# A change to a kernel

A Trainium2 kernel in raw Bass. Each change is traced through the code before it is run; then its result is given, and at the end why.

## The inputs

The reference program's inputs, by name, type and shape:

~~~text
x: float32 [32, 112, 256]
ctx_768: float32 [32, 375, 192]
L0_xattn_Wq: float32 [256, 1024]
L0_xattn_Wkv: float32 [192, 2048]
L0_xattn_Wproj: float32 [1024, 256]
L0_xattn_bproj: float32 [256]
L0_ffn_gate_w: float32 [256, 8]
L0_ffn_gate_up_w: float32 [8, 256, 1024]
L0_ffn_down_w: float32 [8, 512, 256]
~~~

## The kernel

This version passes the check below. Parts that the changes do not touch are left out, as marked.

~~~python
from contextlib import ExitStack
import numpy as np
import concourse.bass as bass
from concourse import mybir
from concourse.alu_op_type import AluOpType as ALU
F32 = mybir.dt.float32
F32R = mybir.dt.float32r
BF16 = mybir.dt.bfloat16
I32 = mybir.dt.int32
U32 = mybir.dt.uint32
ACT = mybir.ActivationFunctionType
AX = mybir.AxisListType
B, LQ, C = 32, 112, 256
LKV, CTX = 375, 192
H, DK = 16, 64
HD = H * DK
P = 128
NP = B // 2
KT, KR = 3, LKV // 3
LKE = LKV + 1
NJ = HD // P
HB = H // 2
CT = CTX - P
EPS = 1e-5
SCALE = DK ** -0.5
E, FF = 8, 512
TOK = B * LQ
CAP = TOK // P * P
assert CAP == TOK
STRIDE = CAP + P
NT = (2 * TOK + E * (P - 1)) // P
assert NT % 4 == 3
IDLE = NT - 2 * TOK // P
FJ = FF // P
def ahead(odd, step):
    out = []
    if step == 0 and odd:
        out += [("xT", 0), ("xT", 1)]
    if step % 2 == 1:
        out.append(("K", step // 2))
        if odd:
            out.append(("q", step // 2))
    if step in (2, 4, 6):
        out.append(("V", (1, step // 2 - 1)))
    if step in (10, 12, 14):
        out.append(("V", (0, step // 2 - 5)))
    if step == 8:
        out += [("yT", 0), ("yT", 1)]
    return [(odd, step, kind, a) for kind, a in out]
PAIR = [it for odd in (0, 1) for s in range(H) for it in ahead(odd, s)]
START = [(1, -1, "yT", 0), (1, -1, "yT", 1)] + [
    it for s in range(H) for it in ahead(1, s) if not (it[2] == "V" and it[3][0] == 1)]
LAST = [it for it in PAIR if it[2] not in ("q", "xT", "yT") and not (it[0] and it[2] == "K")
        and not (it[0] and it[2] == "V" and it[3][0] == 0)]
def n_split(items):
    return sum(it[2] != "V" for it in items)
class Ahead:
    def __init__(self, i):
        self.items = START if i is None else LAST if isinstance(i, int) and i == NP - 1 else PAIR
        k = 0 if i is None else i
        base = 0 if i is None else 1
        self.first = i is None
        self.n0 = base * len(START) + k * len(PAIR)
        self.split0 = base * n_split(START) + k * n_split(PAIR)
        self.v0 = base * (len(START) - n_split(START)) + k * (len(PAIR) - n_split(PAIR))
        self.bank0 = base * len(START) % 2
    def at(self, odd, step):
        return [k for k, it in enumerate(self.items) if it[0] == odd and it[1] == step]
    def find(self, odd, kind, a):
        return [k for k, it in enumerate(self.items) if (it[0], it[2], it[3]) == (odd, kind, a)][0]
    def bank(self, k):
        return (self.bank0 + k) % 2
    def made(self, k):
        return self.n0 + k + 1
    def split(self, k):
        return self.split0 + n_split(self.items[:k + 1])
    def values(self, k):
        return self.v0 + k + 1 - n_split(self.items[:k + 1])
    def split_in_pair_before(self, odd, kind, a):
        k = [n for n, it in enumerate(PAIR) if (it[0], it[2], it[3]) == (odd, kind, a)][0]
        return self.split0 - n_split(PAIR[k + 1:])
    def values_in_pair_before(self, odd, kind, a):
        k = [n for n, it in enumerate(PAIR) if (it[0], it[2], it[3]) == (odd, kind, a)][0]
        return self.v0 - (len(PAIR[k + 1:]) - n_split(PAIR[k + 1:]))
def known(v):
    return isinstance(v, int)
def there(v, end):
    return not known(v) or 0 <= v < end
def over_pairs(eng, body, first=1, end=NP - 1, tail=True):
    for i in range(first):
        body(i)
    with eng.Fori(first, end) as i:
        body(i)
    for i in range(end, NP):
        body(i)
    if tail:
        body(NP)
def over_tiles(body_of, eng):
    body_of(0)
    with eng.Fori(1, NT // 4) as i:
        body_of(i)
    body_of(NT // 4)
def row_at(t, b):
    return t[:, b, :] if known(b) else t[:, bass.ds(b, 1), :].rearrange("p o k -> p (o k)")
def dram_at(t, b):
    return t[b] if known(b) else t[bass.ds(b, 1)].rearrange("o q c -> (o q) c")
def attention_and_experts(nc, x, ctx_in, Wq, Wkv, Wproj, bproj, gate_w, gate_up_w, down_w, out):
    x2_dram = nc.dram_tensor("x2_scratch", [B, LQ, C], F32).ap()
    bins = nc.dram_tensor("bins", [E * STRIDE + IDLE * P, C], F32).ap()
    y_dram = nc.dram_tensor("expert_rows", [NT * P, C], F32).ap()
    with ExitStack() as stack:
        base = (nc.sbuf_base + 63) // 64 * 64
        size = (nc.sbuf_usable_end - base) // 64 * 64 - 64
        stack.enter_context(nc.sbuf_tensor("arena", [P, size // 4], F32))
        place = {"at": base + 64}
        def sb(name, shape, dt):
            bytes_ = int(np.prod(shape[1:])) * (2 if dt == BF16 else 4)
            t = nc.alloc_sbuf_tensor_at(name, shape, dt, offset=place["at"])
            place["at"] += (bytes_ + 31) // 32 * 32
            assert place["at"] <= base + size, name
            return t
        def sem(name):
            return stack.enter_context(nc.semaphore(name))
        ident = sb("ident", [P, P], F32)
        before = sb("before", [LQ, LQ], BF16)
# ... lines 126 to 143 left out
        shared_from = place["at"]
        WqH = sb("WqH", [P, 2, HD], F32R)
        WqL = sb("WqL", [P, 2, HD], F32R)
        WkvH = sb("WkvH", [P, 2 * HD], F32R)
        WkvL = sb("WkvL", [P, 2 * HD], F32R)
        WkvT = sb("WkvT", [P, 2 * HD], F32R)
        WkvU = sb("WkvU", [CT, 2 * HD], F32R)
        WpH = sb("WpH", [P, NJ, C], F32R)
        WpL = sb("WpL", [P, NJ, C], F32R)
        gw = sb("gw", [P, 2, E], F32)
        bias = sb("bias", [LQ, C], F32)
        y_sb = sb("y_sb", [KR, 2, KT, 2 * P], F32)
        yA_h = sb("yA_h", [P, 2, LKE], F32R)
        yA_l = sb("yA_l", [P, 2, LKE], F32R)
        yB = sb("yB", [P, 2, LKE], F32R)
        K_h = sb("K_h", [P, NJ, LKE], F32R)
        K_l = sb("K_l", [P, NJ, LKE], F32R)
        q_h = sb("q_h", [P, NJ, 2 * LQ], F32R)
        q_l = sb("q_l", [P, NJ, 2 * LQ], F32R)
        V = sb("V", [KR, KT, HD], F32)
        prob = sb("prob", [LQ, 2, LKV], F32)
        probT = sb("probT", [KR, 2, KT * LQ], F32)
        neg_max = sb("neg_max", [LQ, 2], F32)
        row_sum = sb("row_sum", [LQ, 2, HB], F32)
        inv_sum = sb("inv_sum", [LQ, HB], F32)
        O_sb = sb("O_sb", [LQ, HD], F32)
        OT_h = sb("OT_h", [P, NJ, LQ], F32R)
        OT_l = sb("OT_l", [P, NJ, LQ], F32R)
        x_sb = sb("x_sb", [LQ, 2, C], F32)
        xn = sb("xn", [LQ, 2, C], F32)
        xT_h = sb("xT_h", [P, 2, 2 * LQ], F32R)
        xT_l = sb("xT_l", [P, 2, 2 * LQ], F32R)
        stat1 = sb("stat1", [LQ, 2, 6], F32)
        mv1 = sb("mv1", [LQ, 2, 2], F32)
        std1 = sb("std1", [LQ, 2, 2], F32)
# ... lines 179 to 232 left out
        first_tile = sb("first_tile", [LQ, 2 * B], F32)
        banks = [stack.enter_context(nc.psum_tensor(f"bank{k}", [P, 512], F32)) for k in range(8)]
        S_ps, PT_ps, A_ps, O_ps, C_ps = banks[0:2], banks[2:4], banks[4:6], banks[6], banks[7]
        gate_ps, up_ps, hT_ps, hidT_ps = banks[0:2], banks[2:4], banks[4], banks[5]
        down_ps = banks[6:8]
        raw_in = [sem(f"raw_in{k}") for k in range(2)]
        small_in = sem("small_in")
        consts = sem("consts")
        passed = sem("passed")
        w_hi, w_lo = sem("w_hi"), sem("w_lo")
        y_in = [sem(f"y_in{k}") for k in range(2)]
        x_in = sem("x_in")
        xres_in = [sem(f"xres_in{k}") for k in range(2)]
        made = sem("made")
        hi_done, lo_done = sem("hi_done"), sem("lo_done")
        v_done = sem("v_done")
        scores_made, max_done, exp_done = sem("scores_made"), sem("max_done"), sem("exp_done")
        probT_made = sem("probT_made")
        probT_even, probT_odd = sem("probT_even"), sem("probT_odd")
        pv_made = sem("pv_made")
        inv_done, O_done = sem("inv_done"), sem("O_done")
        OT_made, OT_hi, OT_lo = sem("OT_made"), sem("OT_hi"), sem("OT_lo")
        proj_made, x2_done, x2_out = sem("proj_made"), sem("x2_done"), [sem("x2_out0"), sem("x2_out1")]
        st1, ag1, eps1, rs1, xn_done = sem("st1"), sem("ag1"), sem("eps1"), sem("rs1"), sem("xn_done")
        xb_done = sem("xb_done")
        st2, ag2, eps2, rs2, hn_done = sem("st2"), sem("ag2"), sem("eps2"), sem("rs2"), sem("hn_done")
        hnT_made, hnT_done = sem("hnT_made"), sem("hnT_done")
        logits_made, top_neg, gates_done = sem("logits_made"), sem("top_neg"), sem("gates_done")
        top_done, topi_done, topf_done = sem("top_done"), sem("topi_done"), sem("topf_done")
        onehot_done, chosen_done = sem("onehot_done"), sem("chosen_done")
        counts_made, binat_done, running_done = sem("counts_made"), sem("binat_done"), sem("running_done")
# ... lines 264 to 266 left out
        scattered = [sem("scattered0"), sem("scattered1")]
# ... lines 268 to 282 left out
        N_CONSTS = 18
        N_PLAN = 18
        block = stack.enter_context(nc.Block())
        @block.sync
        def _(sp):
            def load_y(b, slot):
                rows = ctx_in[b:b + 1] if known(b) else ctx_in[bass.ds(b, 1)]
                rows = rows.rearrange("o (k p) c -> p (o k) c", p=KR)
                sp.dma_start(y_sb[:, slot, :, 0:CTX], rows).then_inc(y_in[slot], 16)
                sp.dma_start(y_sb[:, slot, :, CTX:2 * P], rows[:, :, P:CTX]).then_inc(y_in[slot], 16)
            def load_x(pair):
                rows = x[bass.ds(2 * pair, 2)] if not known(pair) else x[2 * pair:2 * pair + 2]
                sp.dma_start(x_sb[:], rows.rearrange("b q c -> q b c")).then_inc(x_in, 16)
            sp.sem_inc(x2_out[1], 16)
            load_y(0, 0)
# ... lines 298 to 312 left out
            load_x(1)
            sp.wait_ge(made, a.made([k for k, it in enumerate(START) if it[2:] == ("yT", 1)][1]))
            load_y(3, 1)
            sp.wait_ge(consts, 1)
            for k in range(IDLE):
                r = E * STRIDE + k * P
                sp.dma_start(bins[r:r + P, :], zero[:]).then_inc(idle_out, 16)
            def pair(i):
                a = Ahead(i)
                if known(i) and i == NP - 2:
# ... lines 323 to 327 left out
                for odd in (0, 1):
# ... lines 329 to 336 left out
                    if not known(i) or i + 2 < NP:
                        sp.wait_ge(made, a.made(a.find(odd, "yT", 1)))
                        load_y(b + 4, odd)
                    if odd and (not known(i) or i + 2 < NP):
# ... lines 341 to 345 left out
            sp.wait_ge(gates_done, B)
            sp.wait_ge(x2_out[0], 16 * NP)
            sp.wait_ge(x2_out[1], 16 * NP + 16)
            sp.wait_ge(scattered[0], 32 * NP)
            sp.wait_ge(scattered[1], 32 * NP)
            sp.wait_ge(pads_out, 16 * E)
            sp.wait_ge(idle_out, 16 * IDLE)
            def load_rows(t, slot):
                r = sp.value_load(tile_row[0:1, t:t + 1] if known(t) else tile_row[0:1, bass.ds(t, 1)],
                                  min_val=0, max_val=E * STRIDE + (IDLE - 1) * P)
                sp.dma_start(h_in[:, slot, :], bins[bass.ds(r, P), :]).then_inc(h_in_ld[slot], 16)
            def load_x2(b, slot):
                sp.dma_start(g_x[:, slot, :], dram_at(x2_dram, b)).then_inc(gx_in[slot], 16)
# ... lines 359 to 362 left out
            def four_tiles(i):
                for k in range(4):
                    t = 4 * i + k
                    if there(t + 3, NT):
                        if not known(t) or t >= 1:
                            sp.wait_ge(hT_made, t)
                        load_rows(t + 3, (k + 3) % 4)
                    if there(t - 1, NT):
                        sp.wait_ge(y_done, t)
                        rows = y_dram[(t - 1) * P:t * P, :] if known(t) else y_dram[bass.ds(t * P - P, P), :]
                        sp.dma_start(rows, y_out[:, (k + 1) % 2, :]).then_inc(y_store[(k + 1) % 2], 16)
            over_tiles(four_tiles, sp)
            def last_four(i):
                for k in range(4):
                    b = 4 * i + k
                    sp.wait_ge(gout_done, b + 1)
                    sp.dma_start(dram_at(out, b), g_out[:, k, :]).then_inc(out_store[k], 16)
                    if not known(i) or i < B // 4 - 1:
                        load_x2(b + 4, k)
# ... lines 382 to 387 left out
        def _(pool):
# ... lines 389 to 396 left out
            for t in (yA_h, yA_l, yB):
                pool.memset(t[:, :, LKV:LKE].bitcast(F32), 0.0).then_inc(consts, 1)
            pool.iota(iota_e[:], [[1, E]], base=0, channel_multiplier=0,
                      allow_small_or_imprecise_dtypes=True).then_inc(consts, 1)
            pool.iota(iota_tile[:], [[P, CAP // P]], base=0, channel_multiplier=0,
                      allow_small_or_imprecise_dtypes=True).then_inc(consts, 1)
            pool.iota(iota_t[:], [[1, NT]], base=0, channel_multiplier=0,
                      allow_small_or_imprecise_dtypes=True).then_inc(consts, 1)
            pool.iota(iota_p[:], [[STRIDE, E]], base=0, channel_multiplier=1,
                      allow_small_or_imprecise_dtypes=True).then_inc(consts, 1)
            pool.wait_ge(consts, N_CONSTS - 3)
            pool.affine_select(out=ident[:], in_=ident[:], compare_op=ALU.not_equal, fill=1.0, base=0,
# ... lines 409 to 411 left out
            pool.affine_select(out=le_mask[:], in_=le_mask[:], compare_op=ALU.is_ge, fill=0.0, base=0,
                               pattern=[[1, E], [-1, E]], channel_multiplier=0).then_inc(consts, 1)
            def norm_x(pair):
                pool.wait_ge(ag1, 2 * pair + 2)
                pool.sem_inc(passed, 1)
                pool.tensor_scalar(std1[:, :, 0], mv1[:, :, 1], EPS, None, ALU.add).then_inc(eps1, 1)
                pool.wait_ge(eps1, pair + 1)
                pool.tensor_tensor(std1[:, :, 1], std1[:, :, 0], minus_half[:, 0:2], ALU.pow).then_inc(rs1, 1)
                if not known(pair) or pair > 0:
                    a = Ahead(pair - 2 if not known(pair) or pair > 1 else None)
                    pool.wait_ge(made, a.made(a.find(1, "xT", 1)))
                pool.wait_ge(rs1, pair + 1)
                pool.sem_inc(passed, 1)
                for r in range(2):
                    pool.tensor_scalar(xn[:, r, :], x_sb[:, r, :], mv1[:, r, 0:1], std1[:, r, 1:2],
                                       ALU.subtract, ALU.mult).then_inc(xn_done, 1)
            norm_x(0)
            def scatter(b, slot):
                pool.wait_ge(row_done, b + 1)
                pool.sem_inc(passed, 1)
                for k in range(2):
                    pool.indirect_dma_start(bins, bass.IndirectOffsetOnAxis(ap=bin_row[:, slot, k:k + 1], axis=0),
                                            hn[:, slot, :], None).then_inc(scattered[slot], 16)
            def split_expert(e):
                pool.wait_ge(wgu_raw[e], 16)
                pool.tensor_copy(Wgu[:, e, 0], Wgu[:, e, 1].bitcast(F32)).then_inc(wgu_hi, 1)
                pool.wait_ge(wgu_hi, e + 1)
                pool.tensor_tensor(Wgu[:, e, 1], Wgu[:, e, 1].bitcast(F32), Wgu[:, e, 0].bitcast(F32),
                                   ALU.subtract).then_inc(wgu_lo, 1)
            def pair(i):
                for odd in (0, 1):
                    b = 2 * i + odd
                    if there(b, B):
# ... lines 445 to 452 left out
                    if there(b - 1, B):
                        pool.wait_ge(ag2, b)
                        pool.sem_inc(passed, 1)
                        pool.tensor_scalar(std2[:, 0:1], mv2[:, 1:2], EPS, None, ALU.add).then_inc(eps2, 1)
                        pool.wait_ge(eps2, b)
                        pool.tensor_tensor(std2[:, 1:2], std2[:, 0:1], minus_half[:, 0:1], ALU.pow).then_inc(rs2, 1)
                        if not known(b) or b >= 3:
                            pool.wait_ge(scattered[1 - odd], 32 * (i - 1 + odd))
                        pool.wait_ge(rs2, b)
                        pool.sem_inc(passed, 1)
                        pool.tensor_scalar(hn[:, 1 - odd, :], x2[:, 1 - odd, :], mv2[:, 0:1], std2[:, 1:2],
                                           ALU.subtract, ALU.mult).then_inc(hn_done, 1)
                    if not odd and (not known(i) or i + 1 < NP):
                        norm_x(i + 1)
                    if known(i) and i == NP - 1 and not odd:
                        split_expert(0)
            over_pairs(pool, pair, 2)
            pool.wait_ge(plan, 1)
            for e in range(E):
                pool.indirect_dma_start(bins, bass.IndirectOffsetOnAxis(ap=pad_row[:, e:e + 1], axis=0),
                                        zero[:], None).then_inc(pads_out, 16)
            for e in range(1, E):
                split_expert(e)
            for k in range(2):
                pool.wait_ge(y_store[k], 16 * ((NT + 1 - k) // 2))
            def last_four(i):
                for s in range(4):
                    b = 4 * i + s
                    if not known(i) or i > 0:
                        pool.wait_ge(g_in[s], 32 * i)
                        pool.wait_ge(gout_done, b - 3)
                    pool.tensor_copy(row_now[:, s, :], row_at(row_of, b)).then_inc(row_ready, 1)
                    pool.wait_ge(row_ready, b + 1)
                    pool.sem_inc(passed, 1)
                    for k in range(2):
                        pool.indirect_dma_start(g_rows[:, s, k, :], None, y_dram,
                                                bass.IndirectOffsetOnAxis(ap=row_now[:, s, k:k + 1], axis=0)).then_inc(g_in[s], 16)
            last_four(0)
            with pool.Fori(1, B // 4) as i:
                last_four(i)
        @block.scalar
        def _(act):
            def hi_of_weight(dst, slot, loads, scale=1.0):
                act.wait_ge(raw_in[slot], 16 * loads)
                nc.scalar.mul(dst, raw[:, slot, :], scale).then_inc(w_hi, 1)
            def evacuate(a, k):
                odd, step, kind, arg = a.items[k]
                src = A_ps[a.bank(k)]
                act.wait_ge(made, a.made(k))
                if kind == "V":
                    half, t = arg
                    nc.scalar.copy(V[:, t, half * 512:half * 512 + 512], src[0:KR, :]).then_inc(v_done, 1)
                elif kind == "K":
                    nc.scalar.copy(K_h[:, arg, :], src[:, 0:LKE]).then_inc(hi_done, 1)
                elif kind == "q":
                    nc.scalar.copy(q_h[:, arg, :], src[:, 0:2 * LQ]).then_inc(hi_done, 1)
                elif kind == "yT":
                    slot = 0 if step < 0 else odd
                    dst = (yA_h if arg == 0 else yB)[:, slot, 0:LKV]
                    nc.scalar.copy(dst, src[:, 0:LKV]).then_inc(hi_done, 1)
                else:
                    nc.scalar.copy(xT_h[:, :, arg * LQ:arg * LQ + LQ],
                                   src[:, 0:2 * LQ].rearrange("p (k q) -> p k q", k=2)).then_inc(hi_done, 1)
            a = Ahead(None)
            evacuate(a, 0)
            evacuate(a, 1)
            hi_of_weight(WkvH[:], 0, 1)
            hi_of_weight(WkvT[:], 1, 2)
            evacuate(a, 2)
            evacuate(a, 3)
            hi_of_weight(WqH[:].rearrange("p k n -> p (k n)"), 0, 2, SCALE)
            for k in range(4, len(a.items)):
                evacuate(a, k)
            hi_of_weight(WpH[:].rearrange("p k n -> p (k n)"), 1, 3)
            def pair(i):
                a = Ahead(i) if there(i, NP) else None
                for odd in (0, 1):
                    b = 2 * i + odd
                    for s in range(H):
                        g = H * b + s
                        if there(g, B * H):
                            act.wait_ge(max_done, g + 1)
                            if not known(g) or g >= 2:
                                act.wait_ge(probT_made, g - 1)
                            nc.scalar.activation(prob[:, s % 2, :], S_ps[s % 2][0:LQ, 0:LKV], ACT.Exp,
                                                 bias=neg_max[:, s % 2:s % 2 + 1],
                                                 accum_out=row_sum[:, s // HB, s % HB:s % HB + 1]).then_inc(exp_done, 1)
                        items = a.at(odd, s) if a else []
                        for k in items[:1]:
                            evacuate(a, k)
                        if s % 2 == 1 and there(g - 1, B * H):
                            act.wait_ge(probT_made, g)
                            if not known(g) or g >= 3:
                                act.wait_ge(pv_made, g - 2)
                            nc.scalar.copy(probT[:, 0, :], PT_ps[0][0:KR, 0:KT * LQ]).then_inc(probT_even, 1)
                        if s in (3, 11) and there(b - (s == 3), B):
                            half = s == 3
                            n = 2 * (b - half) + half
                            act.wait_ge(OT_made, n + 1)
                            nc.scalar.copy(OT_h[:, 4 * half:4 * half + 4, :].rearrange("p j q -> p (j q)"),
                                           C_ps[:, 0:4 * LQ]).then_inc(OT_hi, 1)
                        for k in items[1:]:
                            evacuate(a, k)
                        if s == 13 and there(b - 1, B):
                            act.wait_ge(top_neg, b)
                            nc.scalar.activation(gates[:], C_ps[0:LQ, 0:E], ACT.Exp,
                                                 bias=neg_top[:, 0:1]).then_inc(gates_done, 1)
            over_pairs(act, pair)
            act.wait_ge(plan, N_PLAN)
            act.wait_ge(counts_made, B)
            act.wait_ge(x2_out[0], 16 * NP)
            act.wait_ge(x2_out[1], 16 * NP + 16)
            act.wait_ge(scattered[0], 32 * NP)
            act.wait_ge(scattered[1], 32 * NP)
            act.wait_ge(h_in_ld[2], 16)
            act.dma_start(Wd[:, 0:early].rearrange("p e k n -> p (e k) n"),
                          down_w[0:early].rearrange("e (k p) n -> p (e k) n", p=P)).then_inc(wd_in, 16)
            for e in range(1, E):
                act.dma_start(Wgu[:, e, 1].bitcast(F32),
                              gate_up_w[e].rearrange("(k p) n -> p k n", p=P)).then_inc(wgu_raw[e], 16)
            def hi_of_rows(t, slot):
                act.wait_ge(hT_made, t + 1)
                nc.scalar.copy(hT_h[:, slot].rearrange("p k n -> p (k n)"), hT_ps[:, 0:2 * P]).then_inc(hT_hi, 1)
            hi_of_rows(0, 0)
            def four_tiles(i):
                for k in range(4):
                    t = 4 * i + k
                    if there(t, NT):
                        act.wait_ge(gate_made, t + 1)
                        if not known(t) or t >= 1:
                            act.wait_ge(hid_done, t)
                        nc.scalar.activation(silu[:], gate_ps[k % 2][:], ACT.Silu).then_inc(silu_done, 1)
                    if there(t + 1, NT):
                        hi_of_rows(t + 1, (k + 1) % 2)
                    if there(t - 1, NT):
                        act.wait_ge(down_made, t)
                        if not known(t) or t >= 3:
                            act.wait_ge(y_store[(k + 1) % 2], 16 * (2 * i + (k - 1) // 2))
                        nc.scalar.copy(y_out[:, (k + 1) % 2, :], down_ps[(k + 1) % 2][:, 0:C]).then_inc(y_done, 1)
            over_tiles(four_tiles, act)
        @block.vector
        def _(dve):
            def norm_x(pair):
                dve.wait_ge(x_in, 16 * (pair + 1))
                if not known(pair) or pair > 0:
                    dve.wait_ge(xn_done, 2 * pair)
                for r in range(2):
                    nc.vector.bn_stats(stat1[:, r, :], x_sb[:, r, :]).then_inc(st1, 1)
                for r in range(2):
                    dve.wait_ge(st1, 2 * pair + 1 + r)
                    dve.sem_inc(passed, 1)
                    nc.vector.bn_aggr(mv1[:, r, :], stat1[:, r, :]).then_inc(ag1, 1)
            def low_part(a, k):
                odd, step, kind, arg = a.items[k]
                if kind == "V":
                    return
                src = A_ps[a.bank(k)]
                dve.wait_ge(hi_done, a.split(k))
                if kind == "K":
                    lo, ps, hi = K_l[:, arg, :], src[:, 0:LKE], K_h[:, arg, :]
                elif kind == "q":
                    lo, ps, hi = q_l[:, arg, :], src[:, 0:2 * LQ], q_h[:, arg, :]
                elif kind == "yT":
                    slot = 0 if step < 0 else odd
                    if arg == 0:
                        lo, ps, hi = yA_l[:, slot, 0:LKV], src[:, 0:LKV], yA_h[:, slot, 0:LKV]
                    else:
                        lo, ps, hi = yB[CT:P, slot, 0:LKV], src[CT:P, 0:LKV], yB[CT:P, slot, 0:LKV]
                else:
                    lo, hi = xT_l[:, :, arg * LQ:arg * LQ + LQ], xT_h[:, :, arg * LQ:arg * LQ + LQ]
                    ps = src[:, 0:2 * LQ].rearrange("p (k q) -> p k q", k=2)
                nc.vector.tensor_tensor(lo, ps, hi.bitcast(F32), ALU.subtract).then_inc(lo_done, 1)
            a = Ahead(None)
            low_part(a, 0)
            low_part(a, 1)
            norm_x(0)
            dve.wait_ge(w_hi, 1)
            nc.vector.tensor_tensor(WkvL[:], raw[:, 0, :], WkvH[:].bitcast(F32), ALU.subtract).then_inc(w_lo, 1)
            dve.wait_ge(w_hi, 2)
            nc.vector.tensor_tensor(WkvU[:], raw[0:CT, 1, :], WkvT[0:CT, :].bitcast(F32), ALU.subtract).then_inc(w_lo, 1)
            low_part(a, 2)
            low_part(a, 3)
            dve.wait_ge(w_hi, 3)
            nc.vector.scalar_tensor_tensor(WqL[:].rearrange("p k n -> p (k n)"), raw[:, 0, :], SCALE,
                                           WqH[:].rearrange("p k n -> p (k n)").bitcast(F32),
                                           ALU.mult, ALU.subtract).then_inc(w_lo, 1)
            for k in range(4, len(a.items)):
                low_part(a, k)
            dve.wait_ge(w_hi, 4)
            nc.vector.tensor_tensor(WpL[:].rearrange("p k n -> p (k n)"), raw[:, 1, :],
                                    WpH[:].rearrange("p k n -> p (k n)").bitcast(F32), ALU.subtract).then_inc(w_lo, 1)
            def invert_sums(n, k):
                dve.wait_ge(exp_done, HB * n + HB)
                nc.vector.reciprocal(inv_sum[:], row_sum[:, k, :]).then_inc(inv_done, 1)
            def normalise(n, k):
                dve.wait_ge(inv_done, n + 1)
                dve.wait_ge(pv_made, HB * n + HB)
                nc.vector.tensor_tensor(O_sb[:, k * 512:k * 512 + 512].rearrange("p (h d) -> p h d", h=HB),
                                        O_ps[0:LQ, :].rearrange("p (h d) -> p h d", h=HB),
                                        inv_sum[:].unsqueeze(2).to_broadcast([LQ, HB, DK]),
                                        ALU.mult).then_inc(O_done, 1)
            def residual(i, b, slot):
                dve.wait_ge(proj_made, b + 1)
                dve.wait_ge(xb_done, b + 1)
                if not known(b) or b >= 2:
                    dve.wait_ge(x2_out[slot], 16 * i)
                nc.vector.tensor_tensor(x2[:, slot, :], C_ps[0:LQ, 0:C], x_bias[:, slot, :], ALU.add).then_inc(x2_done, 1)
                dve.wait_ge(x2_done, b + 1)
                nc.vector.bn_stats(stat2[:], x2[:, slot, :]).then_inc(st2, 1)
                dve.wait_ge(st2, b + 1)
                dve.sem_inc(passed, 1)
                nc.vector.bn_aggr(mv2[:], stat2[:]).then_inc(ag2, 1)
            def choose(b):
                dve.wait_ge(gates_done, b + 1)
                dve.sem_inc(passed, 1)
                nc.vector.max(top[:], gates[:]).then_inc(top_done, 1)
                dve.wait_ge(top_done, b + 1)
                dve.sem_inc(passed, 1)
                nc.vector.max_index(top_i[:], top[:], gates[:]).then_inc(topi_done, 1)
            def mark(b):
# ... lines 673 to 683 left out
                dve.wait_ge(tinv_done, b + 1)
                nc.vector.tensor_scalar(row_at(share, b), top[:, 0:2], inv_top[:, 0:1], None, ALU.mult).then_inc(kept, 1)
            def assign(b, slot):
                dve.wait_ge(counts_made, b + 1)
# ... lines 688 to 698 left out
                nc.vector.tensor_copy(row_at(choice, b), top_f[:]).then_inc(kept, 1)
            def pair(i):
                a = Ahead(i) if there(i, NP) else None
                for odd in (0, 1):
                    b = 2 * i + odd
                    for s in range(H):
# ... lines 705 to 709 left out
                        if there(g, B * H):
                            dve.wait_ge(scores_made, g + 1)
                            nc.vector.tensor_reduce(neg_max[:, s % 2:s % 2 + 1], S_ps[s % 2][0:LQ, 0:LKV],
                                                    AX.X, ALU.max, negate=True).then_inc(max_done, 1)
                        items = a.at(odd, s) if a else []
                        for k in items[:1]:
# ... lines 716 to 721 left out
                        if s in (3, 11) and there(b - (s == 3), B):
                            half = int(s == 3)
                            dve.wait_ge(OT_hi, 2 * (b - half) + half + 1)
                            nc.vector.tensor_tensor(OT_l[:, 4 * half:4 * half + 4, :].rearrange("p j q -> p (j q)"),
                                                    C_ps[:, 0:4 * LQ],
                                                    OT_h[:, 4 * half:4 * half + 4, :].rearrange("p j q -> p (j q)").bitcast(F32),
                                                    ALU.subtract).then_inc(OT_lo, 1)
                        if s == 1 and there(b - 2, B):
                            assign(b - 2, odd)
# ... lines 731 to 737 left out
                        if there(b - 1, B):
                            if s == 13:
                                dve.wait_ge(logits_made, b)
                                nc.vector.tensor_reduce(neg_top[:], C_ps[0:LQ, 0:E], AX.X, ALU.max,
                                                        negate=True).then_inc(top_neg, 1)
                            if s == 14:
                                choose(b - 1)
# ... lines 745 to 754 left out
            def step(ins):
                done[0] += 1
                ins.then_inc(plan, 1)
                dve.wait_ge(plan, done[0])
# ... lines 759 to 784 left out
            def lo_of_rows(t, slot):
                dve.wait_ge(hT_hi, t + 1)
                nc.vector.tensor_tensor(hT_l[:, slot].rearrange("p k n -> p (k n)"), hT_ps[:, 0:2 * P],
                                        hT_h[:, slot].rearrange("p k n -> p (k n)").bitcast(F32),
                                        ALU.subtract).then_inc(hT_lo, 1)
            lo_of_rows(0, 0)
            def four_tiles(i):
                for k in range(4):
                    t = 4 * i + k
                    if there(t - 1, NT):
                        dve.wait_ge(hidT_made, t)
                        nc.vector.tensor_copy(hidT[:].rearrange("p j n -> p (j n)"), hidT_ps[:]).then_inc(hidT_done, 1)
                    if there(t + 1, NT):
                        lo_of_rows(t + 1, (k + 1) % 2)
                    if there(t, NT):
                        dve.wait_ge(silu_done, t + 1)
                        dve.wait_ge(up_made, t + 1)
                        nc.vector.tensor_tensor(hid[:], up_ps[k % 2][:], silu[:], ALU.mult).then_inc(hid_done, 1)
# ... lines 803 to 820 left out
        def _(pe):
            mm = nc.tensor.matmul
            def split_product(dst, pairs):
                todo = [(w, m) for wh, wl, mh, ml in pairs for w, m in ((wh, mh), (wh, ml), (wl, mh))]
                for n, (w, m) in enumerate(todo):
                    last = mm(dst, w, m, start=n == 0, stop=n == len(todo) - 1)
                return last
            def make(a, k, pair):
                odd, step, kind, arg = a.items[k]
                dst = A_ps[a.bank(k)]
                if not a.first or k >= 2:
                    if k >= 2:
                        if a.items[k - 2][2] == "V":
                            pe.wait_ge(v_done, a.values(k - 2))
                        else:
                            pe.wait_ge(lo_done, a.split(k - 2))
                    else:
                        pe.wait_ge(lo_done, a.split0 - 1 + k)
                slot = 1 - odd
                if kind == "yT":
                    slot = 0 if step < 0 else odd
                    pe.wait_ge(y_in[slot], 32 * (1 if a.first else pair + 2))
                    for t in range(KT):
                        last = nc.tensor.transpose(dst[:, t * KR:t * KR + KR], y_sb[:, slot, t, arg * P:arg * P + P],
                                                   ident[0:KR, 0:KR])
                elif kind == "xT":
                    pe.wait_ge(xn_done, 2 * (0 if a.first else pair + 1) + arg + 1)
                    for t in range(2):
                        last = nc.tensor.transpose(dst[:, t * LQ:t * LQ + LQ], xn[:, arg, t * P:t * P + P],
                                                   ident[0:LQ, 0:LQ])
                elif kind == "K":
                    if arg == 0:
                        pe.wait_ge(lo_done, context_split(a, odd))
                    c = slice(arg * P, arg * P + P)
                    last = product_ctx(dst[:, 0:LKE], c, slot, slice(0, LKE), True)
                elif kind == "q":
                    if arg == 0:
                        pe.wait_ge(lo_done, a.split(a.find(1, "xT", 1)))
                        if a.first:
                            pe.wait_ge(w_lo, 3)
# ... lines 861 to 863 left out
                else:
# ... lines 865 to 868 left out
                    last = product_ctx(dst[0:KR, :], c, slot, slice(t * KR, t * KR + KR), False)
                last.then_inc(made, 1)
            def product_ctx(dst, c, slot, rows, weights_stay):
                todo = [(WkvH[:, c], yA_h[:, slot, rows]), (WkvH[:, c], yA_l[:, slot, rows]),
                        (WkvL[:, c], yA_h[:, slot, rows]), (WkvT[:, c], yB[:, slot, rows]),
                        (WkvU[:, c], yB[0:CT, slot, rows])]
                for n, (w, y) in enumerate(todo):
                    last = mm(dst, w if weights_stay else y, y if weights_stay else w,
                              start=n == 0, stop=n == len(todo) - 1)
                return last
            def context_split(a, odd):
                if a.first:
                    return 2
                if odd:
                    return a.split(a.find(0, "yT", 1))
                return a.split_in_pair_before(1, "yT", 1)
            pe.wait_ge(consts, N_CONSTS)
            a = Ahead(None)
            for k in range(len(a.items)):
                if k == 4:
                    pe.wait_ge(w_lo, 2)
                make(a, k, None)
            def scores(a, i, odd, s, g):
                j, r = s // 2, s % 2
                if r == 0:
                    if odd:
                        pe.wait_ge(lo_done, a.split(a.find(0, "K", j)))
                    else:
                        pe.wait_ge(lo_done, a.split_in_pair_before(1, "q", j))
                if not known(g) or g >= 2:
                    pe.wait_ge(exp_done, g - 1)
                rows = slice(r * DK, r * DK + DK)
                q = slice(odd * LQ, odd * LQ + LQ)
                split_product(S_ps[r][0:LQ, 0:LKE], [(q_h[rows, j, q], q_l[rows, j, q], K_h[rows, j, :],
                                                      K_l[rows, j, :])]).then_inc(scores_made, 1)
            def turn_prob(i, odd, s, g):
                k, nth = (s - 1) % 2, 8 * (2 * i + odd) + (s - 1) // 2
                pe.wait_ge(exp_done, g + 1)
                if not known(g) or g >= 2:
                    pe.wait_ge(probT_odd if k else probT_even, nth)
                for t in range(KT):
                    last = nc.tensor.transpose(PT_ps[k][0:KR, t * LQ:t * LQ + LQ],
                                               prob[:, k, t * KR:t * KR + KR], ident[0:LQ, 0:LQ])
                last.then_inc(probT_made, 1)
            def weigh(a, i, odd, s, g):
                k, nth, head = s % 2, 8 * (2 * i + odd) + (s - 2) // 2, (s - 2) % H
                if head % HB == 0:
                    if not known(g) or g >= HB:
                        pe.wait_ge(O_done, 2 * (2 * i + odd) + head // HB)
                    if head:
                        pe.wait_ge(v_done, a.values(a.find(odd, "V", (1, KT - 1))))
                    elif odd:
                        pe.wait_ge(v_done, a.values(a.find(0, "V", (0, KT - 1))))
                    else:
                        pe.wait_ge(v_done, a.values_in_pair_before(1, "V", (0, KT - 1)))
                pe.wait_ge(probT_odd if k else probT_even, nth + 1)
                for t in range(KT):
                    last = mm(O_ps[0:LQ, head % HB * DK:head % HB * DK + DK], probT[:, k, t * LQ:t * LQ + LQ],
                              V[:, t, head * DK:head * DK + DK], start=t == 0, stop=t == KT - 1)
                last.then_inc(pv_made, 1)
            def turn_O(half):
                for j in range(4):
                    last = nc.tensor.transpose(C_ps[:, j * LQ:j * LQ + LQ],
                                               O_sb[:, (4 * half + j) * P:(4 * half + j) * P + P], ident[0:LQ, 0:LQ])
                last.then_inc(OT_made, 1)
            def after_attention(b, s, odd):
                if s == 1 and there(b - 2, B):
                    pe.wait_ge(chosen_done, b - 1)
                    pe.wait_ge(gates_done, b - 1)
                    mm(C_ps[0:LQ, 0:E], before[:], chosen[:], start=True, stop=True)
                    mm(C_ps[:, E:2 * E], ones[:], chosen[:], start=True, stop=True).then_inc(counts_made, 1)
                if s == 3 and there(b - 1, B):
                    pe.wait_ge(O_done, 2 * b)
# ... lines 942 to 944 left out
                if s == 5 and there(b - 1, B):
# ... lines 946 to 948 left out
                    split_product(C_ps[0:LQ, 0:C], [(OT_h[:, j, :], OT_l[:, j, :], WpH[:, j, :], WpL[:, j, :])
                                                    for j in range(NJ)]).then_inc(proj_made, 1)
                if s == 8 and there(b - 1, B):
                    pe.wait_ge(x2_done, b)
                    pe.wait_ge(hn_done, b)
                    for t in range(2):
                        last = nc.tensor.transpose(C_ps[:, t * LQ:t * LQ + LQ], hn[:, 1 - odd, t * P:t * P + P],
                                                   ident[0:LQ, 0:LQ])
                    last.then_inc(hnT_made, 1)
                if s == 11 and there(b, B):
                    pe.wait_ge(O_done, 2 * b + 1)
# ... lines 960 to 962 left out
                if s == 13 and there(b - 1, B):
# ... lines 964 to 968 left out
                    for t in range(2):
                        last = mm(C_ps[0:LQ, 0:E], hnT[:, t, :], gw[:, t, :], start=t == 0, stop=t == 1)
                    last.then_inc(logits_made, 1)
            def pair(i):
                a = Ahead(i) if there(i, NP) else None
                for odd in (0, 1):
# ... lines 975 to 992 left out
            def turn_rows(i, t, slot):
                pe.wait_ge(h_in_ld[slot], 16 * (i + 1))
                for j in range(2):
                    last = nc.tensor.transpose(hT_ps[:, j * P:j * P + P], h_in[:, slot, j * P:j * P + P], ident[:])
                last.then_inc(hT_made, 1)
            def experts_from(i, first, n):
                c = 4 * i + first + 1
                return nc.values_load_multi_w_load_instructions(
                    tile_expert[0:1, c:c + n] if known(i) else tile_expert[0:1, bass.ds(c, n)],
                    engines=(mybir.EngineType.PE,), min_val=0, max_val=E - 1)[1]
            def hidden(dst, e, slot, half):
                c = slice(half * FF, half * FF + FF)
                return split_product(dst, [(hT_h[:, slot, j, :], hT_l[:, slot, j, :], Wgu[:, e, 0, j, c], Wgu[:, e, 1, j, c])
                                           for j in range(2)])
            turn_rows(0, 0, 0)
            def four_tiles(i):
                experts = experts_from(i, -1, 4) + experts_from(i, 3, 1)
                for k in range(4):
# ... lines 1011 to 1018 left out
                    if there(t - 1, NT):
# ... lines 1020 to 1022 left out
                        for j in range(FJ):
                            last = nc.tensor.transpose(hidT_ps[:, j * P:j * P + P], hid[:, j * P:j * P + P], ident[:])
                        last.then_inc(hidT_made, 1)
                    if there(t + 1, NT):
                        turn_rows(i if k < 3 else i + 1, t + 1, (k + 1) % 4)
# ... lines 1028 to 1031 left out
                    if there(t - 1, NT):
# ... lines 1033 to 1038 left out
                        for j in range(FJ):
                            last = mm(down_ps[(k + 1) % 2][:, 0:C], hidT[:, j, :], Wd[:, experts[k], j, :],
                                      start=j == 0, stop=j == FJ - 1)
                        last.then_inc(down_made, 1)
            over_tiles(four_tiles, pe)
_INS = ["x", "ctx_768", "L0_xattn_Wq", "L0_xattn_Wkv", "L0_xattn_Wproj", "L0_xattn_bproj",
        "L0_ffn_gate_w", "L0_ffn_gate_up_w", "L0_ffn_down_w"]
def kernel(**inputs):
# ... lines 1047 to 1050 left out
    for name in _INS:
        a = np.ascontiguousarray(inputs[name])
        arrays[f"in_{name}"] = a
        args.append(nc.dram_tensor(f"in_{name}", a.shape, mybir.dt.from_np(a.dtype), kind="ExternalInput").ap())
    out = nc.dram_tensor("out", (B, LQ, C), F32, kind="ExternalOutput").ap()
# ... lines 1056 to 1059 left out
~~~

## The check

Each version is built for the chip and then run in the instruction-level simulator with its race detector on. The run must end, and the outputs must be finite and agree with the reference within bounds. A version can fail by a data race, a semaphore race, a deadlock, NaN or inf, wrong values, a read of memory that it has not written, or a refusal by the build. The simulator fills memory that was never written with NaN and refuses most reads of bytes that still belong to an earlier tile.

## Change 1, to the kernel above

~~~diff
--- before.py
+++ after.py
@@ -52,6 +52,7 @@
     it for s in range(H) for it in ahead(1, s) if not (it[2] == "V" and it[3][0] == 1)]
 LAST = [it for it in PAIR if it[2] not in ("q", "xT", "yT") and not (it[0] and it[2] == "K")
         and not (it[0] and it[2] == "V" and it[3][0] == 0)]
+HEAD_ROWS = [slice(0, DK), slice(DK, P)]
 def n_split(items):
     return sum(it[2] != "V" for it in items)
 class Ahead:
@@ -156,10 +157,10 @@
         yA_h = sb("yA_h", [P, 2, LKE], F32R)
         yA_l = sb("yA_l", [P, 2, LKE], F32R)
         yB = sb("yB", [P, 2, LKE], F32R)
-        K_h = sb("K_h", [P, NJ, LKE], F32R)
-        K_l = sb("K_l", [P, NJ, LKE], F32R)
+        K_hl = sb("K_hl", [P, H, LKE], F32R)
         q_h = sb("q_h", [P, NJ, 2 * LQ], F32R)
         q_l = sb("q_l", [P, NJ, 2 * LQ], F32R)
+        q_hh = sb("q_hh", [P, H, 2 * LQ], F32R)
         V = sb("V", [KR, KT, HD], F32)
         prob = sb("prob", [LQ, 2, LKV], F32)
         probT = sb("probT", [KR, 2, KT * LQ], F32)
@@ -245,6 +246,7 @@
         xres_in = [sem(f"xres_in{k}") for k in range(2)]
         made = sem("made")
         hi_done, lo_done = sem("hi_done"), sem("lo_done")
+        q_twice = sem("q_twice")
         v_done = sem("v_done")
         scores_made, max_done, exp_done = sem("scores_made"), sem("max_done"), sem("exp_done")
         probT_made = sem("probT_made")
@@ -426,6 +428,17 @@
                     pool.tensor_scalar(xn[:, r, :], x_sb[:, r, :], mv1[:, r, 0:1], std1[:, r, 1:2],
                                        ALU.subtract, ALU.mult).then_inc(xn_done, 1)
             norm_x(0)
+            def double_q(a, of_pair, j):
+                pool.wait_ge(hi_done, a.split(a.find(1, "q", j)))
+                pool.sem_inc(passed, 1)
+                for n in range(4):
+                    r, rows = n // 2, HEAD_ROWS[n % 2]
+                    pool.tensor_copy(q_hh[rows, 2 * j + r, :],
+                                     q_h[HEAD_ROWS[r], j, :].bitcast(F32)).then_inc(q_twice, 1)
+                    pool.wait_ge(q_twice, 4 * (NJ * of_pair + j) + n + 1)
+                    pool.sem_inc(passed, 1)
+            for j in range(NJ):
+                double_q(Ahead(None), 0, j)
             def scatter(b, slot):
                 pool.wait_ge(row_done, b + 1)
                 pool.sem_inc(passed, 1)
@@ -466,6 +479,12 @@
                         norm_x(i + 1)
                     if known(i) and i == NP - 1 and not odd:
                         split_expert(0)
+                    if odd and (not known(i) or i < NP - 1):
+                        for k in range(2):
+                            if not known(i) or i > 0:
+                                pool.wait_ge(scattered[k], 32 * i)
+                        for j in range(NJ):
+                            double_q(Ahead(i), i + 1, j)
             over_pairs(pool, pair, 2)
             pool.wait_ge(plan, 1)
             for e in range(E):
@@ -495,7 +514,7 @@
             def hi_of_weight(dst, slot, loads, scale=1.0):
                 act.wait_ge(raw_in[slot], 16 * loads)
                 nc.scalar.mul(dst, raw[:, slot, :], scale).then_inc(w_hi, 1)
-            def evacuate(a, k):
+            def evacuate(a, k, pair=0):
                 odd, step, kind, arg = a.items[k]
                 src = A_ps[a.bank(k)]
                 act.wait_ge(made, a.made(k))
@@ -503,8 +522,12 @@
                     half, t = arg
                     nc.scalar.copy(V[:, t, half * 512:half * 512 + 512], src[0:KR, :]).then_inc(v_done, 1)
                 elif kind == "K":
-                    nc.scalar.copy(K_h[:, arg, :], src[:, 0:LKE]).then_inc(hi_done, 1)
+                    for r, rows in enumerate(HEAD_ROWS):
+                        last = nc.scalar.copy(K_hl[rows, 2 * arg + r, :], src[rows, 0:LKE])
+                    last.then_inc(hi_done, 1)
                 elif kind == "q":
+                    if not a.first:
+                        act.wait_ge(q_twice, 4 * (NJ * pair + arg + 1))
                     nc.scalar.copy(q_h[:, arg, :], src[:, 0:2 * LQ]).then_inc(hi_done, 1)
                 elif kind == "yT":
                     slot = 0 if step < 0 else odd
@@ -539,7 +562,7 @@
                                                  accum_out=row_sum[:, s // HB, s % HB:s % HB + 1]).then_inc(exp_done, 1)
                         items = a.at(odd, s) if a else []
                         for k in items[:1]:
-                            evacuate(a, k)
+                            evacuate(a, k, i)
                         if s % 2 == 1 and there(g - 1, B * H):
                             act.wait_ge(probT_made, g)
                             if not known(g) or g >= 3:
@@ -552,7 +575,7 @@
                             nc.scalar.copy(OT_h[:, 4 * half:4 * half + 4, :].rearrange("p j q -> p (j q)"),
                                            C_ps[:, 0:4 * LQ]).then_inc(OT_hi, 1)
                         for k in items[1:]:
-                            evacuate(a, k)
+                            evacuate(a, k, i)
                         if s == 13 and there(b - 1, B):
                             act.wait_ge(top_neg, b)
                             nc.scalar.activation(gates[:], C_ps[0:LQ, 0:E], ACT.Exp,
@@ -609,7 +632,11 @@
                 src = A_ps[a.bank(k)]
                 dve.wait_ge(hi_done, a.split(k))
                 if kind == "K":
-                    lo, ps, hi = K_l[:, arg, :], src[:, 0:LKE], K_h[:, arg, :]
+                    for r, rows in enumerate(HEAD_ROWS):
+                        last = nc.vector.tensor_tensor(K_hl[HEAD_ROWS[1 - r], 2 * arg + r, :], src[rows, 0:LKE],
+                                                       K_hl[rows, 2 * arg + r, :].bitcast(F32), ALU.subtract)
+                    last.then_inc(lo_done, 1)
+                    return
                 elif kind == "q":
                     lo, ps, hi = q_l[:, arg, :], src[:, 0:2 * LQ], q_h[:, arg, :]
                 elif kind == "yT":
@@ -895,12 +922,13 @@
                         pe.wait_ge(lo_done, a.split(a.find(0, "K", j)))
                     else:
                         pe.wait_ge(lo_done, a.split_in_pair_before(1, "q", j))
+                        pe.wait_ge(q_twice, 4 * (NJ * i + j + 1))
                 if not known(g) or g >= 2:
                     pe.wait_ge(exp_done, g - 1)
-                rows = slice(r * DK, r * DK + DK)
                 q = slice(odd * LQ, odd * LQ + LQ)
-                split_product(S_ps[r][0:LQ, 0:LKE], [(q_h[rows, j, q], q_l[rows, j, q], K_h[rows, j, :],
-                                                      K_l[rows, j, :])]).then_inc(scores_made, 1)
+                dst, rows = S_ps[r][0:LQ, 0:LKE], HEAD_ROWS[r]
+                mm(dst, q_hh[:, s, q], K_hl[:, s, :], start=True, stop=False)
+                mm(dst, q_l[rows, j, q], K_hl[rows, s, :], start=False, stop=True).then_inc(scores_made, 1)
             def turn_prob(i, odd, s, g):
                 k, nth = (s - 1) % 2, 8 * (2 * i + odd) + (s - 1) // 2
                 pe.wait_ge(exp_done, g + 1)
~~~

### Trace

**Step 1. The hunks.**
- `HEAD_ROWS` names partitions 0–63 and 64–127.
- `K_h`, `K_l` `[128,8,376]` become `K_hl` `[128,16,376]`, and `q_hh` `[128,16,224]` is new, both F32R.
- New semaphore `q_twice`.
- Pool: `double_q` copies `q_h` into `q_hh`. It is called 8 times after `norm_x(0)` and 8 times at the end of each pair below 15, there behind waits on `scattered` from pair 1 on.
- ScalarE: K evacuation becomes two half copies, q evacuation waits on `q_twice`, and `evacuate` gets the pair.
- VectorE: K low part becomes two subtractions that cross partition halves.
- PE: an even batch's scores wait on `q_twice`. Three 64-row matmuls become one of 128 rows and one of 64, in `S_ps[r]`.

**Step 2. Space.** `K_h` plus `K_l` took 2·8·376·4 = 24064 bytes, and `K_hl` takes 16·376·4 = 24064. `q_hh` adds 16·224·4 = 14336 bytes. The printed attention buffers from `WqH` to `std1` come to about 157.4 KB before, and about 171.7 KB now. `raw`, `x2`, `hn` and `x_bias` stand in lines left out, so the total cannot be formed. A `raw` of two 2048-wide slots would add 16384 bytes and the small buffers several KB, well under the 208 KiB that the Trainium skill gives on its SBUF page. No overflow is shown.

**Step 3. Is the product the same?** The old sum was q_h·K_h + q_h·K_l + q_l·K_h over 64 rows.
- Head s = 2j+r, take s = 5 (j = 2, r = 1). ScalarE writes `K_hl[64:128, 5]` with the high part of PSUM rows 64–127. VectorE writes `K_hl[0:64, 5]` with `src[64:128] - K_hl[64:128, 5]`, the low part.
- `double_q` with n = 2, 3 writes `q_hh[0:64, 5]` and `q_hh[64:128, 5]`, both from `q_h[64:128, 2]`.
- The 128-row matmul gives q_h·K_l + q_h·K_h, and the second gives `q_l[64:128,2]`·`K_hl[64:128,5]`, or q_l·K_h.

For s = 4 the halves swap, n = 0, 1 serve. All three terms are there once. The copy reads rounded F32R bits as F32 and writes F32R, so no value is lost.

**Step 4. Operand legality.** The VectorE subtraction has one PSUM and one SBUF input, so neither the two-PSUM-input rule nor the two-SBUF-quadrant hang applies. Its output starts in another quadrant than its inputs; the Trainium skill's VectorE page describes no refusal for that. Pool's copy touches SBUF only. Is its shift of 64 partitions allowed? The Trainium skill does not say for a Pool copy; it warns only about reads of what another core wrote without a semaphore wait. Each copy here reads `q_h`, which ScalarE wrote, behind `hi_done`, and no copy reads `q_hh`. The shift stays a small open risk. The matmul operands match in rows: 0–127 both, then `rows` both.

**Step 5. One bank, two row extents.** For r = 1 the full-height matmul and then one at rows 64–127 write `S_ps[1]`. Can they collide? The warning concerns different row tiles of one tiling mode running at once. The first uses every row group, so the second is not in a disjoint tile, and the TensorE page states that matmuls start and complete in program order. `start=True` is on the first only, so the second accumulates on the same columns. `product_ctx` also mixes 128-row and 64-row products in a bank, though at row 0.

**Step 6. One increment for two instructions.** `last.then_inc(hi_done, 1)` sits only on the second K copy. VectorE's first subtraction reads what the first copy wrote. ScalarE's queue is strict FIFO by the TensorE and PSUM pages, and both copies are engine instructions of the same kind, so the second's completion follows the first's. The same holds for the two VectorE subtractions and `lo_done`. The counters still rise by one per K item, so every `a.split(k)` is unchanged. VectorE touches the bank only after both copies, so there is no collision there.

**Step 7. `q_twice` counts.**
- START: j = 0..7 with `of_pair` 0 ends at 32; inside, copy n waits for 4j+n+1, its own increment.
- Pair 0, even: PE at j = 0 waits 4, at j = 7 waits 32. All are supplied by START.
- Pair 0, odd: evacuation of q j waits 4(j+1), already met. Pool then runs `double_q(Ahead(0), 1, j)`, reaching 33..64.
- Pair 7: evacuation waits 4(56+j+1), supplied at the end of pair 6.
- Pair 14 writes for pair 15, ending at 512. PE in pair 15 waits at most 4(120+8) = 512. `LAST` has no q, and `i < NP - 1` stops Pool.

The odd batch and r = 1 follow a wait for all four copies of j. Only Pool increments this semaphore, so no value has two sources.

**Step 8. Overwrites of q.** `q_h[:, j]` is rewritten in pair i only after `q_twice` 4(8i+j+1), the last Pool read of the old data. VectorE's old read is behind `lo_done`, which PE takes before later work. Is `q_hh[:, 2j+1]` still read when Pool rewrites it? Pool waits `hi_done` for the new q j, which follows its `made`. The order of `scores` and `make` inside PE's `pair` is left out. The old `q_h` had exactly these readers and an earlier overwriter, the ScalarE copy itself, so the new write is later on the same chain. `K_hl` heads 2j and 2j+1 have the same readers as old column j. `q_l` is unchanged.

**Step 9. Can Pool block the others?** At the end of pair i Pool waits for q 7, made at odd step 15. What must Pool have given by then? `norm_x(i+1)` is in its even half, `hn` for batches 2i−1 and 2i is in its halves, and PE's odd s = 8 wait `hn_done` ≥ 2i+1 is met before `double_q`. Batch 2i+1's `hn` is needed at s = 8 of the next even half, after `double_q` has ended. In START only `norm_x(0)` is needed for xT, and it precedes the calls. Nothing printed waits on Pool's next pair before step 15.

**Step 10. The `scattered` wait.** At i = 1 it asks 32 per slot, batches 0 and 1. The scatter call is in lines left out. `assign(b - 2, odd)` at s = 1 and the tail to b = 33 suggest scatters of b−2, so pair 1 issues batches 0 and 1 before this wait. At i = 15 and 16 the block is skipped. A later scatter position would deadlock, but the final `32 * NP` waits and the tail fit b−2.

**Step 11. Reuse by the expert phase.** Later buffers move by 14336 bytes. ScalarE's loads wait `counts_made` B, which follows all scores on PE. Expert 0 is split during pair 15 in 16384 bytes of `Wgu`, but the placement line is left out. `q_hh` lies after `q_l`, so nothing before it moves.

**Step 12. Forecast.** No printed line gives a certain fault. The riskiest new access is Pool's rewrite of `q_hh` against PE's reads, closed by `pool.wait_ge(hi_done, a.split(a.find(1, "q", j)))` on one side and `pe.wait_ge(q_twice, 4 * (NJ * i + j + 1))` on the other. What remains is the unseen layout and scatter position, and the partition shift on Pool. The version is expected to pass.

Verdict before the run: it passes the check (chance of passing: 79 in 100).

### Result

The version passed the check.

## Why change 1 passed

A near version failed with a data race:

~~~text
RaceCondition: Serialization hazard (Pool instruction with Q7 core 0 reading SBUF partitions 64-79 then Pool instruction with Q7 core 4 reading SBUF partitions 64-79): the earlier instruction is Pool instruction #59 and engine Pool is only synchronized with Pool instructions through #27 when the current instruction issues; two Q7 cores both reading, or both writing, the same 16 SBUF partitions at the same time can corrupt data and hang the Pool engine (seen on trn2 hardware). Make the Pool engine wait for the earlier instruction's completion before it issues the current one.
Earlier instruction:
[cut]
~~~

From that version to this one (the hunks that bear on the fault; 2 others are left out):

~~~diff
--- before.py
+++ after.py
@@ -429,12 +429,15 @@
                                        ALU.subtract, ALU.mult).then_inc(xn_done, 1)
             norm_x(0)
-            def double_q(a, j):
+            def double_q(a, of_pair, j):
                 pool.wait_ge(hi_done, a.split(a.find(1, "q", j)))
-                for r in range(2):
-                    for rows in HEAD_ROWS:
-                        last = pool.tensor_copy(q_hh[rows, 2 * j + r, :], q_h[HEAD_ROWS[r], j, :].bitcast(F32))
-                last.then_inc(q_twice, 1)
+                pool.sem_inc(passed, 1)
+                for n in range(4):
+                    r, rows = n // 2, HEAD_ROWS[n % 2]
+                    pool.tensor_copy(q_hh[rows, 2 * j + r, :],
+                                     q_h[HEAD_ROWS[r], j, :].bitcast(F32)).then_inc(q_twice, 1)
+                    pool.wait_ge(q_twice, 4 * (NJ * of_pair + j) + n + 1)
+                    pool.sem_inc(passed, 1)
             for j in range(NJ):
-                double_q(Ahead(None), j)
+                double_q(Ahead(None), 0, j)
             def scatter(b, slot):
                 pool.wait_ge(row_done, b + 1)
@@ -478,6 +481,9 @@
                         split_expert(0)
                     if odd and (not known(i) or i < NP - 1):
+                        for k in range(2):
+                            if not known(i) or i > 0:
+                                pool.wait_ge(scattered[k], 32 * i)
                         for j in range(NJ):
-                            double_q(Ahead(i), j)
+                            double_q(Ahead(i), i + 1, j)
             over_pairs(pool, pair, 2)
             pool.wait_ge(plan, 1)
~~~

The easiest place to break is Pool's new `double_q`, whose copies shift data between partition halves. Q7 cores are counted from the start partition of the operand. A copy reading `q_h[HEAD_ROWS[1], j, :]` therefore reads partitions 64-79 with core 0, while an instruction starting at partition 0 reaches 64-79 with core 4. Program order on Pool does not order the cores between instructions, as the Trainium skill's GPSIMD page states for reads after writes; the message extends this to two reads or two writes of the same 16 partitions.

What keeps it right is `pool.wait_ge(q_twice, 4 * (NJ * of_pair + j) + n + 1)` after every copy, each with its own `then_inc(q_twice, 1)`. The near version incremented only on `last`, and Pool never waited on `q_twice`, neither between copies nor after the last one. Its message names a core 0 read and then a core 4 read of partitions 64-79, with Pool synchronized only through #27 when #59 is the earlier instruction. All four copies read with cores 0-3 only, so the core 4 read is not a copy: it belongs to a later Pool instruction that starts at partition 0 and reaches past partition 64, as the 112-row ones do. The printed part of the message does not name it. The final wait inside each call covers what follows, and the new waits on `scattered` at `32 * i` order earlier scatters, which read `hn` and `bin_row`, before the copies. Whether the `scattered` waits alone are needed is not run.

The trace in hindsight. The forecast was right, but the main risk was closed by too narrow a reason. Step 4 says the skill "warns only about reads of what another core wrote" and closes on "no copy reads `q_hh`"; the message shows that two cores reading the same 16 partitions is also a hazard, so a Pool wait for the copies' completion decides the case, and for the reported pair it is the wait after a call's last copy. Step 7 counted those waits correctly (4j+n+1, 32 after START, 33..64, 512) but gave them no purpose. Step 12 names the `q_hh` rewrite against PE as riskiest; the near run failed on Pool against Pool instead. Steps 2, 8, 10 and 11 rested on left-out lines. The pass settles space, the scatter position and the build's acceptance of the partition shift; it settles nothing about the shift on a chip.

To carry over. When Pool compute instructions with different start partitions are added, map each operand's partitions to Q7 cores from its own start, and check that a completion wait separates any two instructions in which different cores read, or write, the same 16 partitions.
